# A change to a kernel

A Trainium2 kernel in raw Bass. Each change is traced through the code before it is run; then its result is given, and at the end why.

## The inputs

The reference program's inputs, by name, type and shape:

~~~text
x: float32 [32, 256, 256]
ctx_1024: float32 [32, 77, 256]
g_xattn: float32 [2]
g_ffn: float32 [2]
L0_xattn_Wq: float32 [256, 256]
L0_xattn_bq: float32 [256]
L0_xattn_Wkv: float32 [512, 256]
L0_xattn_bkv: float32 [512]
L0_xattn_Wo: float32 [256, 256]
L0_xattn_bo: float32 [256]
L0_ffn_w_freq_real: float32 [256, 256]
L0_ffn_w_freq_imag: float32 [256, 256]
L0_ffn_bias: float32 [256]
L1_xattn_wq: float32 [256, 256]
L1_xattn_wk: float32 [256, 256]
L1_xattn_wv: float32 [256, 256]
L1_xattn_wo: float32 [256, 256]
L1_xattn_rel_bias: float32 [32, 16]
L1_ffn_gate_w: float32 [8, 256]
L1_ffn_w_up: float32 [8, 512, 256]
L1_ffn_w_down: float32 [8, 256, 512]
L1_ffn_expert_bias: float32 [8]
~~~

## The kernel

This version passes the check below. Parts that the changes do not touch are left out, as marked.

~~~python
import math
from contextlib import ExitStack, contextmanager
import numpy as np
import concourse.bass as bass
from concourse import mybir
F32, F32R, BF16 = mybir.dt.float32, mybir.dt.float32r, mybir.dt.bfloat16
U32, I32 = mybir.dt.uint32, mybir.dt.int32
ALU, ACT, AX = mybir.AluOpType, mybir.ActivationFunctionType, mybir.AxisListType
P = 128
B, T, D = 32, 256, 256
S = 77
H, DH = 16, 16
G, HG = 2, 8
NC, NK = T // P, D // P
S0, S1 = 64, S - 64
NJ = HG // 2
MAIN, REST = HG * S0, HG * S1
KEYS = MAIN + REST
VW = DH + 1
GV = HG * VW
E, HID = 8, 512
NH = HID // P
TOK = B * T
PAIRS = B // 2
CAP = TOK + P
IDLE = E * CAP
NT = 2 * TOK // P + E
DEEP = 4
ROW = D + 1
EPS = 1e-5
LINE = T + S - 1
TURNS = ("t0", "a0", "t1", "t2", "a1", "t3")
def buckets(distance):
    nb, most = 16, 128
    rp = np.abs(distance)
    exact = nb // 2
    ratio = np.log(np.maximum(rp, 1).astype(np.float32) / np.float32(exact))
    large = exact + (ratio / np.float32(math.log(most / exact)) * np.float32(nb - exact)).astype(np.int32)
    return (distance > 0) * nb + np.where(rp < exact, rp, np.minimum(large, nb - 1))
# ... lines 40 to 49 left out
    before = p[:, None] < p[None, :]
# ... lines 51 to 61 left out
WQ, WK, WO = (WQ0, WQ1), (WK0, WK1), (WO0, WO1)
def build(nc, a, out):
    acc = out
    sorted_rows = nc.dram_tensor("sorted_rows", [IDLE + P, ROW], F32, kind="Internal").ap()
    bias_line = nc.dram_tensor("bias_line", [H, LINE], F32, kind="Internal").ap()
# ... lines 67 to 69 left out
    def sbuf(ctx, name, shape, dt=F32):
        return ctx.enter_context(nc.sbuf_tensor(name, shape, dt))
    with keep:
        sems = {}
        def sem(name):
            if name not in sems:
                sems[name] = keep.enter_context(nc.semaphore(name))
            return sems[name]
        bank = [keep.enter_context(nc.psum_tensor(f"bank{i}", [P, 512], F32)) for i in range(5, 8)]
        sc = keep.enter_context(nc.psum_tensor("scores", [P, 5, 512], F32))
        bankA, bankB, bankC = bank
# ... lines 81 to 87 left out
        w_hi = sb1("w_hi", [P, 9, NK, D], F32R)
        w_lo = sb1("w_lo", [P, 9, NK, D], F32R)
# ... lines 90 to 100 left out
        bq = sb1("bq", [P, G])
        bk = sb1("bk", [P, 2, G])
# ... lines 103 to 119 left out
        t_hi = [sb1(f"t_hi{u}", [P, NK, T], F32R) for u in range(2)]
        t_lo = [sb1(f"t_lo{u}", [P, NK, T], F32R) for u in range(2)]
        q_hi = [sb1(f"q_hi{u}", [P, G, T], F32R) for u in range(2)]
        q_lo = [sb1(f"q_lo{u}", [P, G, T], F32R) for u in range(2)]
        ctx = [sb1(f"ctx{u}", [P, NK, S]) for u in range(2)]
        c_hi = sb1("c_hi", [P, NK, 2, 2 * S0 + REST], F32R)
        c_lo = sb1("c_lo", [P, NK, 2, 2 * S0 + REST], F32R)
        SP = S + 1
# ... lines 128 to 176 left out
        WEIGHTS = ((WQ0, "wq0_t"), (WK0, "wk0_t"), (WO0, "wo0_t"), (WV0, "wv0_t"),
# ... lines 178 to 191 left out
        SMALL = 16 * 16
        TABLES = 16 * (2 + HG + 4 * NC)
        LINKS = 56
        TOKEN_BANKS = (2, 3, 0, 1)
        def view(t, offset, dims, part0=0, parts=P):
            row = t[:].ap[0][0]
            return bass.AP(t, part0 * row + offset, [[row, parts], *dims])
# ... lines 199 to 214 left out
        def passes(hi_a, lo_a, hi_b, lo_b):
            return ((hi_a, hi_b), (lo_a, hi_b), (hi_a, lo_b))
        def cols(t, l, u, g, tile):
            return t[:, l, u, g, tile * P:tile * P + (P if tile < NJ else REST)]
        def carrier(engine):
            engine.sem_inc(sem("carried"), 1)
        def num(t, per, more):
            return t[0] * per + (t[1] * per + more)
        def wait(engine, name, value):
            if not isinstance(value, int) or value > 0:
                engine.wait_ge(sem(name), value)
        def half(do, a, slots):
            def fill(slot):
                for stage, *args in slots.get(slot, ()):
                    do[stage](*args)
# ... lines 230 to 233 left out
            for n in range(1, 5):
                do["by_token"](*a, n)
            do["join_max"](*a)
            do["queries_low"](*a)
            fill(3)
            do["turn_max"](*a)
            fill(4)
            do["by_key"](*a, 0)
            fill(5)
            do["by_key"](*a, 1)
            fill(6)
            do["by_key"](*a, 2)
            fill(7)
            do["sums"](*a, 0, 0)
            do["sums"](*a, 0, 1)
            fill(8)
# ... lines 250 to 253 left out
        def steps(*parts):
            return {n: [step for part in parts for step in part.get(n, ())] for n in range(1, 11)}
        def ffn_steps(u, t, more):
            return {1: [("turn", "a0", u, t, False)], 2: [("turn_low", "a0", u, t)], 3: [("output", 0, u, t)], 4: [("norm", 1, u, t)],
                    6: [("turn", "t1", u, t, more), ("turn_low", "t1", u, t)], 7: [("ffn", u, t)], 8: [("norm", 2, u, t)],
                    9: [("turn", "t2", u, t, False), ("turn_low", "t2", u, t)]}
        def router_steps(u, t, more):
            return {1: [("turn", "a1", u, t, False)], 2: [("turn_low", "a1", u, t)], 3: [("output", 1, u, t)], 4: [("norm", 3, u, t)],
                    6: [("turn", "t3", u, t, more), ("turn_low", "t3", u, t)], 7: [("gate", u, t)], 8: [("choose", u, t)],
                    10: [("places", u, t), ("weigh", u, t), ("send", u, t)]}
        def start_steps(u, t):
            return {6: [("stats0", u, t)], 7: [("norm", 0, u, t)], 9: [("turn", "t0", u, t, False), ("turn_low", "t0", u, t)]}
        def spread_steps(l, u, t):
            return {4: [("spread", l, u, t, 0)], 5: [("spread", l, u, t, 1), ("spread", l, u, t, 2)], 6: [("spread", l, u, t, 3)]}
        def part1_order(do, fori):
            every = ("queries", "by_token", "join_max", "queries_low", "turn_max", "by_key", "sums", "turn", "turn_low", "output",
                     "norm", "ffn", "gate", "choose", "places", "stats0", "spread", "weigh", "send", "split_ctx", "keys", "values",
                     "values_rest", "loads", "load_x", "store_x")
            do = {name: do.get(name, lambda *args: None) for name in every}
            def first_half(t, *more):
                half(do, (0, t, 0), steps(*more, {4: [("values", 1, t)], 6: [("values_rest", 1, t)]}, spread_steps(0, 1, t), start_steps(1, t)))
            def second_half(t, more):
                n = (t[0], t[1] + 1)
                half(do, (1, t, 0), steps(ffn_steps(0, t, False), spread_steps(1, 0, t),
                                          {7: [("split_ctx", 0, n), ("split_ctx", 1, n)]} if more else {}))
            def third_half(t, more):
                n = (t[0], t[1] + 1)
                half(do, (0, t, 1), steps(ffn_steps(1, t, more), spread_steps(1, 1, t), {3: [("keys", 0, n)]} if more else {}))
            def fourth_half(t, more):
                n = (t[0], t[1] + 1)
                extra = (spread_steps(0, 0, n), {3: [("keys", 1, n)], 4: [("values", 0, n)], 6: [("values_rest", 0, n)]},
                         start_steps(0, n)) if more else ()
                half(do, (1, t, 1), steps(router_steps(0, t, more), *extra))
            start = (0, 0)
            do["loads"](start)
            for u in range(2):
                do["load_x"](u, start)
            for u in range(2):
                do["split_ctx"](u, start)
            for l in range(2):
                do["keys"](l, start)
            for n in range(4):
                do["spread"](0, 0, start, n)
            do["values"](0, start)
            do["values_rest"](0, start)
            do["stats0"](0, start)
            do["norm"](0, 0, start)
            do["turn"]("t0", 0, start, False)
            do["turn_low"]("t0", 0, start)
            first_half(start)
            with fori(0, PAIRS - 1) as it:
                t, n = (it, 0), (it, 1)
                do["loads"](n)
                second_half(t, True)
                third_half(t, True)
                do["load_x"](0, n)
                do["store_x"](0, t)
                fourth_half(t, True)
                do["load_x"](1, n)
                do["store_x"](1, t)
                first_half(n, router_steps(1, t, False))
            t = (PAIRS - 1, 0)
            second_half(t, False)
            third_half(t, False)
            do["store_x"](0, t)
            fourth_half(t, False)
            do["store_x"](1, t)
            for slot in router_steps(1, t, False).values():
                for stage, *args in slot:
                    do[stage](*args)
# ... lines 324 to 396 left out
            def loads(t):
                for u in range(2):
                    wait(sp, f"c_hi_ready{u}", num(t, 1, 0))
                    wait(sp, f"c_lo_ready{u}", num(t, 1, 0))
                    sp.dma_start(ctx[u][:], a["ctx_t"][bass.ds(num(t, 2, u), 1), :, :]
                                 .rearrange("b (k p) s -> p (b k) s", p=P)).then_inc(sem(f"ctx_in{u}"), 16)
            def load_x(u, t):
                wait(sp, f"x_added{u}", num(t, 3, 0))
                sp.dma_start(x[u][:], a["x_rows"][bass.ds(num(t, 2 * T, u * T), T), :]
                             .rearrange("(c p) d -> p c d", p=P)).then_inc(sem(f"x_in{u}"), 16)
            def store_x(u, t):
                sp.wait_ge(sem(f"x_added{u}"), num(t, 3, 3))
                sp.dma_start(acc[bass.ds(num(t, 2 * T, u * T), T), :].rearrange("(c p) d -> p c d", p=P), x_end[:])\
                  .then_inc(sem(f"x_out{u}"), 16)
# ... lines 411 to 426 left out
            def load(k, j):
                if j >= DEEP:
                    sp.wait_ge(sem("xe_used"), k * DEEP + (j - DEEP + 1))
                    sp.wait_ge(sem("ids_ready"), k * DEEP + (j - DEEP + 1))
                carrier(sp)
                row = sp.value_load(tile_table[0:1, bass.ds(k * DEEP + j, 1)], min_val=0, max_val=IDLE)
                sp.dma_start(xe[j % DEEP][:], sorted_rows[bass.ds(row, P), :]).then_inc(sem(f"xe_in{j % DEEP}"), 16)
# ... lines 434 to 439 left out
        def _(pool):
# ... lines 441 to 462 left out
            for e in range(2):
                for l in range(2):
                    for u in range(2):
                        pool.memset(view(vb, (l * 2 + u) * G * NJ * GV + e * VW + DH,
                                         [[NJ * GV, G], [GV + 2 * VW, NJ], [1, 1]], e * S0, S0), 1.0).then_inc(sem("v_ones"), 1)
                pool.wait_ge(sem("v_ones"), 4 * (e + 1))
            pool.wait_ge(sem("small_in"), SMALL)
            for l in range(2):
                for u in range(2):
                    for g in range(G):
                        pool.tensor_copy(vr[:, l, u, g, :, DH], head_of_rest[0:REST, :]).then_inc(sem("v_ones"), 1)
            def pow_var(s, u, t):
                pool.wait_ge(sem(f"var_ready{u}"), num(t, 4, s + 1))
                pool.tensor_tensor(rstd[u][:], var[u][:], half_power[:], ALU.pow).then_inc(sem(f"rstd_ready{u}"), 1)
            def norm(s, u, t):
                if s < 2:
                    pool.wait_ge(sem(f"xn_ready{u}"), num(t, 4, s + 1))
                    pool.tensor_tensor(x[u][:], x[u][:], (bo_row, ffn_row)[s][:, None, :].to_broadcast([P, NC, D]), ALU.add)\
                        .then_inc(sem(f"x_biased{u}"), 1)
            def spread(l, u, t, n):
                if n == 0:
                    pool.wait_ge(sem(f"k_hi_ready{l}"), num(t, 1, 1))
                    pool.wait_ge(sem(f"k_lo_ready{l}"), num(t, 1, 1))
                    wait(pool, f"sc_done{u}", num(t, 2 * (G + 1), (l - 1) * (G + 1)))
                to, k = ((kb_hi, k_hi), (kb_lo, k_lo))[n % 2]
                g = n // 2
# ... lines 489 to 491 left out
                pool.tensor_tensor(to[:, l, u, g, MAIN:KEYS].rearrange("p (h s) -> p h s", h=HG),
                                   k[:, l, g, u, None, S0:S].to_broadcast([P, HG, S1]), mask.to_broadcast([P, HG, S1]), ALU.mult)\
                    .then_inc(sem(f"kb_ready{l}{u}"), 1)
            def send(u, t):
                pool.wait_ge(sem(f"place_ready{u}"), num(t, 1, 1))
                pool.wait_ge(sem(f"routed_ready{u}"), num(t, 1, 1))
# ... lines 498 to 504 left out
            pool.wait_ge(sem("consts"), 9)
            pool.wait_ge(sem("setup_vec"), 1)
            part1_order({
                "stats0": lambda u, t: pow_var(0, u, t), "output": lambda l, u, t: pow_var(2 * l + 1, u, t),
                "ffn": lambda u, t: pow_var(2, u, t), "norm": norm, "spread": spread, "send": send,
            }, pool.Fori)
            pool.wait_ge(sem("ends_ready"), 1)
# ... lines 512 to 528 left out
        def _(act):
# ... lines 530 to 550 left out
            def split_ctx(u, t):
                act.wait_ge(sem(f"ctx_in{u}"), num(t, 16, 16))
                if u == 0:
                    wait(act, "v_done1", num(t, 2, 0))
                act.activation(c_hi[:, :, u, 0:2 * S0].rearrange("p k (e s) -> p k e s", e=2),
                               ctx[u][:, :, None, 0:S0].to_broadcast([P, NK, 2, S0]), ACT.Copy)
                act.activation(c_hi[:, :, u, 2 * S0:].rearrange("p k (h s) -> p k h s", h=HG),
                               ctx[u][:, :, None, S0:S].to_broadcast([P, NK, HG, S1]), ACT.Copy).then_inc(sem(f"c_hi_ready{u}"), 1)
            def keys(l, t):
                act.wait_ge(sem(f"k_done{l}"), num(t, 1, 1))
                for u in range(2):
                    wait(act, f"kb_ready{l}{u}", num(t, 4, 0))
                for g in range(G):
                    last = act.activation(k_hi[:, l, g].rearrange("p u s -> p (u s)"), bankC[:, g * 2 * SP:(g + 1) * 2 * SP],
                                          ACT.Identity, bias=bk[:, l, g:g + 1])
                last.then_inc(sem(f"k_hi_ready{l}"), 1)
            def turn(name, u, t, more):
                act.wait_ge(sem(f"turned{u}"), num(t, len(TURNS), TURNS.index(name) + 1))
                act.activation(t_hi[u][:].rearrange("p k t -> p (k t)"), bankC[:], ACT.Copy).then_inc(sem(f"t_hi_ready{u}"), 1)
            def queries(u, t, l):
                act.wait_ge(sem(f"q_done{u}"), num(t, 2, l + 1))
                for g in range(G):
                    last = act.activation(q_hi[u][:, g], bankA[:, g * T:(g + 1) * T], ACT.Identity,
                                          bias=bq[:, g:g + 1] if l == 0 else bk[:, 1, g:g + 1])
                last.then_inc(sem(f"q_hi_ready{u}"), 1)
            def turn_max(u, t, l):
                act.wait_ge(sem(f"mt_done{u}"), num(t, 2, l + 1))
                act.activation(neg_mx[u][:], sc[0:H, 0, 0:T], ACT.Copy, scale=-1.0).then_inc(sem(f"neg_mx_ready{u}"), 1)
            def by_key(u, t, l, g):
                scale = DH ** -0.5 if l == 0 else 1.0
                if g == 0:
                    wait(act, f"pvc_done{u}", num(t, 2 * NC, l * NC))
                act.wait_ge(sem(f"sc_done{u}"), num(t, 2 * (G + 1), l * (G + 1) + g + 1))
                if g < G:
                    act.activation(pr[u][:, g].rearrange("p j t -> p (j t)"), sc[:, 2 * g:2 * g + 2, :].rearrange("p b n -> p (b n)"),
                                   ACT.Exp, scale=scale).then_inc(sem(f"exp_done{u}"), 1)
                else:
                    act.activation(pr_rest[u][:].rearrange("p g t -> p (g t)"), sc[0:REST, 4, :], ACT.Exp, scale=scale)\
                        .then_inc(sem(f"exp_done{u}"), 1)
            def choose(u, t):
                act.wait_ge(sem(f"z_done{u}"), num(t, 1, 1))
                act.activation(es[u][:].rearrange("p c e -> p (c e)"), bankB[:, 0:NC * E], ACT.Exp, scale=-1.0)\
                    .then_inc(sem(f"es_ready{u}"), 1)
            def weigh(u, t):
                act.wait_ge(sem(f"weight_ready{u}"), num(t, 1, 1))
                wait(act, f"scattered{u}", num(t, 64, 0))
                for j in range(2):
                    for c in range(NC):
                        last = act.activation(routed[u][:, j, c, 0:D], xr[:, c, :], ACT.Copy, scale=weight[u][:, j, c:c + 1])
                last.then_inc(sem(f"routed_ready{u}"), 1)
            part1_order({"split_ctx": split_ctx, "keys": keys, "turn": turn, "queries": queries, "turn_max": turn_max,
                         "by_key": by_key, "choose": choose, "weigh": weigh}, act.Fori)
            for n in range(2 * E):
                act.wait_ge(sem(f"raw_in{n % 4}"), 16 * (n // 4 + 1))
                act.activation((up_hi, down_hi)[n % 2][:, n // 2], raw[n % 4][:], ACT.Copy).then_inc(sem("part_hi"), 1)
            def xt_part(k, j):
                act.wait_ge(sem("xe_used"), k * DEEP + (j + 1))
                act.activation(xt_hi[j % 2][:].rearrange("p k t -> p (k t)"), sc[:, j % 2, 0:D], ACT.Copy).then_inc(sem("xt_hi_ready"), 1)
            def up_part(k, j):
                act.wait_ge(sem("up_done"), k * DEEP + (j + 1))
                act.activation(relu[j % 2][:], sc[:, 2 + j % 2, :], ACT.Relu).then_inc(sem("relu_ready"), 1)
            def down_part(k, j):
                act.wait_ge(sem("down_done"), k * DEEP + (j + 1))
                if j >= DEEP:
                    act.wait_ge(sem("added"), k * (DEEP * 16) + (j + 1 - DEEP) * 16)
                act.activation(y[j % DEEP][:], (bankA, bankB)[j % 2][:, 0:D], ACT.Copy, scale=gates[:, 3:4]).then_inc(sem("y_ready"), 1)
            def ht_part(k, j):
                act.wait_ge(sem("ht_done"), k * DEEP + (j + 1))
                act.activation(ht_hi[j % 2][:].rearrange("p k t -> p (k t)"), bank_ht[j % 2], ACT.Copy).then_inc(sem("ht_hi_ready"), 1)
            in_order(act.Fori, up_part, xt_part, down_part, ht_part)
        @block.vector
        def _(dve):
            links = [0]
            def link(ins, t=(0, 0)):
                links[0] += 1
                ins.then_inc(sem("dve_link"), 1)
                dve.wait_ge(sem("dve_link"), links[0] if isinstance(t[0], int) else t[0] * LINKS + links[0])
# ... lines 628 to 651 left out
            dve.wait_ge(sem("w_hi_ready"), len(WEIGHTS) + 1)
            dve.tensor_tensor(w_lo[:, WF], wf_full, w_hi[:, WF], ALU.subtract).then_inc(sem("w_split"), 1)
            dve.wait_ge(sem("bias_hi_ready"), 2)
            dve.tensor_tensor(bias_lo[:, :, 0:NJ, :], bias_f[:].rearrange("p (g j) t -> p g j t", g=G), bias_hi[:, :, 0:NJ, :], ALU.subtract)
            dve.tensor_tensor(bias_lo[0:REST, :, NJ, :], bias_rest_f, bias_hi[0:REST, :, NJ, :], ALU.subtract).then_inc(sem("bias_lo_ready"), 1)
            dve.wait_ge(sem("bias_t_ready"), 2)
            dve.wait_ge(sem("bias_lo_ready"), 1)
            dve.wait_ge(sem("consts"), 9)
            dve.tensor_copy(half_dve[:], gates[:, 0:1]).then_inc(sem("setup_vec"), 1)
            dve.wait_ge(sem("v_ones"), 16)
            def split_ctx(u, t):
                dve.wait_ge(sem(f"c_hi_ready{u}"), num(t, 1, 1))
                dve.tensor_tensor(c_lo[:, :, u, 0:2 * S0].rearrange("p k (e s) -> p k e s", e=2),
                                  ctx[u][:, :, None, 0:S0].to_broadcast([P, NK, 2, S0]),
                                  c_hi[:, :, u, 0:2 * S0].rearrange("p k (e s) -> p k e s", e=2), ALU.subtract)
                dve.tensor_tensor(c_lo[:, :, u, 2 * S0:].rearrange("p k (h s) -> p k h s", h=HG),
                                  ctx[u][:, :, None, S0:S].to_broadcast([P, NK, HG, S1]),
                                  c_hi[:, :, u, 2 * S0:].rearrange("p k (h s) -> p k h s", h=HG), ALU.subtract)\
                   .then_inc(sem(f"c_lo_ready{u}"), 1)
            def keys(l, t):
                dve.wait_ge(sem(f"k_hi_ready{l}"), num(t, 1, 1))
                for g in range(G):
                    last = dve.scalar_tensor_tensor(
                        out=k_lo[:, l, g].rearrange("p u s -> p (u s)"), in0=bankC[:, g * 2 * SP:(g + 1) * 2 * SP],
                        scalar=bk[:, l, g:g + 1], in1=k_hi[:, l, g].rearrange("p u s -> p (u s)"), op0=ALU.add, op1=ALU.subtract)
                last.then_inc(sem(f"k_lo_ready{l}"), 1)
            def stats_of(s, u, t):
                rows = x_end if s == 3 else x[u]
                if s == 0:
                    dve.wait_ge(sem(f"x_in{u}"), num(t, 16, 16))
                for c in range(NC):
                    last = dve.bn_stats(stats[u][:, c], rows[:, c])
                link(last, t)
                carrier(dve)
                for c in range(NC):
                    last = dve.bn_aggr(mv[u][:, c], stats[u][:, c])
                link(last, t)
                dve.tensor_scalar(var[u][:], mv[u][:, :, 1], EPS, None, ALU.add).then_inc(sem(f"var_ready{u}"), 1)
            def norm(s, u, t):
                dve.wait_ge(sem(f"rstd_ready{u}"), num(t, 4, s + 1))
                if s == 3:
                    wait(dve, f"routed_ready{1 - u}", num(t, 1, u))
                rows, to = (x_end, xr) if s == 3 else (x[u], xn[u])
                for c in range(NC):
                    last = dve.tensor_scalar(to[:, c], rows[:, c], mv[u][:, c, 0:1], rstd[u][:, c:c + 1], ALU.subtract, ALU.mult)
                last.then_inc(sem(f"xn_ready{u}"), 1)
            def turn_low(name, u, t):
                dve.wait_ge(sem(f"t_hi_ready{u}"), num(t, len(TURNS), TURNS.index(name) + 1))
                dve.tensor_tensor(t_lo[u][:].rearrange("p k t -> p (k t)"), bankC[:],
                                  t_hi[u][:].rearrange("p k t -> p (k t)"), ALU.subtract).then_inc(sem(f"t_lo_ready{u}"), 1)
            def add_x(s, u, t):
                dve.wait_ge(sem(f"o_done{u}"), num(t, 3, s + 1))
                if s < 2:
                    dve.wait_ge(sem(f"x_biased{u}"), num(t, 2, s + 1))
                else:
                    wait(dve, f"x_out{1 - u}", num(t, 16, 16 * u))
                dve.tensor_tensor((x_end if s == 2 else x[u])[:].rearrange("p c d -> p (c d)"), x[u][:].rearrange("p c d -> p (c d)"),
                                  bankB[:], ALU.add).then_inc(sem(f"x_added{u}"), 1)
                dve.wait_ge(sem(f"x_added{u}"), num(t, 3, s + 1))
                stats_of(s + 1, u, t)
            def values(u, t):
                dve.wait_ge(sem(f"v_done{u}"), num(t, 2, 1))
                for l in range(2):
                    for e in range(2):
                        dst = view(vb, (l * 2 + u) * G * NJ * GV + e * VW, [[NJ * GV, G], [GV + 2 * VW, NJ], [1, DH]], e * S0, S0)
                        pat = [[P, G], [2 * DH, NJ], [1, DH]]
                        src = view(bankA, l * D + e * DH, pat, e * S0, S0)
                        if l == 0:
                            last = dve.tensor_tensor(dst, src, view(bv_row, e * DH, pat, e * S0, S0), ALU.add)
                        else:
                            last = dve.tensor_copy(dst, src)
                last.then_inc(sem(f"v_ready{u}"), 1)
            def values_rest(u, t):
                dve.wait_ge(sem(f"v_done{u}"), num(t, 2, 2))
                wait(dve, f"v_ready{1 - u}", num(t, 2, 2 * u))
                link(dve.tensor_tensor(v_tmp[:], bankA[0:REST, 0:D], bv_row[0:REST, :], ALU.add), t)
                for g in range(G):
                    mask = head_of_rest[0:REST, :, None].to_broadcast([REST, HG, DH])
                    dve.tensor_tensor(vr[:, 0, u, g, :, 0:DH], v_tmp[:, g * P:(g + 1) * P].rearrange("p (h d) -> p h d", h=HG), mask, ALU.mult)
                    last = dve.tensor_tensor(vr[:, 1, u, g, :, 0:DH], bankA[0:REST, D + g * P:D + (g + 1) * P].rearrange("p (h d) -> p h d", h=HG), mask, ALU.mult)
                last.then_inc(sem(f"v_ready{u}"), 1)
            def queries_low(u, t, l):
                dve.wait_ge(sem(f"q_hi_ready{u}"), num(t, 2, l + 1))
                for g in range(G):
                    last = dve.scalar_tensor_tensor(
                        out=q_lo[u][:, g], in0=bankA[:, g * T:(g + 1) * T], scalar=bq[:, g:g + 1] if l == 0 else bk[:, 1, g:g + 1],
                        in1=q_hi[u][:, g], op0=ALU.add, op1=ALU.subtract)
                last.then_inc(sem(f"q_lo_ready{u}"), 1)
            def by_token(u, t, l, n):
                dve.wait_ge(sem(f"m_done{u}"), num(t, 10, l * 5 + n + 1))
                if n < NC * G:
                    b = TOKEN_BANKS[n]
                    c, g = b // G, b % G
                    dve.tensor_reduce(mx[u][:, c, g * HG:(g + 1) * HG], sc[:, b, :].rearrange("p (h s) -> p h s", h=HG),
                                      AX.X, ALU.max).then_inc(sem(f"m_read{u}"), 1)
                else:
                    dve.tensor_reduce(mx_rest[:].rearrange("p c h -> p (c h)"), sc[:, 4, 0:NC * G * REST].rearrange("p (h s) -> p h s", s=S1),
                                      AX.X, ALU.max).then_inc(sem(f"m_read{u}"), 1)
            def join_max(u, t, l):
                dve.wait_ge(sem(f"m_read{u}"), num(t, 10, l * 5 + 5))
                dve.tensor_tensor(mx[u][:], mx[u][:], mx_rest[:], ALU.max).then_inc(sem(f"mx_ready{u}"), 1)
            def sums(u, t, l, c, g):
                if g == 0:
                    return
                o = sc[:, c, 0:H * VW].rearrange("p (h v) -> p h v", v=VW)
                dve.wait_ge(sem(f"pvc_done{u}"), num(t, 2 * NC, l * NC + c + 1))
                link(dve.reciprocal(rden[:, c], o[:, :, DH]), t)
                dve.tensor_tensor(xn[u][:, c].rearrange("p (h d) -> p h d", d=DH), o[:, :, 0:DH],
                                  rden[:, c, :, None].to_broadcast([P, H, DH]), ALU.mult).then_inc(sem(f"attn_ready{u}"), 1)
            def choose(u, t):
                dve.wait_ge(sem(f"es_ready{u}"), num(t, 1, 1))
# ... lines 763 to 770 left out
                for c in range(NC):
                    last = dve.max_index(top_i[:, c], top[:, c], biased[:, c])
                link(last, t)
                link(dve.tensor_copy(top_f[:], top_i[:, :, 0:2]), t)
                for j in range(2):
                    last = dve.tensor_tensor(hot[:, j], iota_e[:, None, :].to_broadcast([P, NC, E]),
                                             top_f[:, :, j:j + 1].to_broadcast([P, NC, E]), ALU.is_equal)
                link(last, t)
                wait(dve, f"ranks_done{1 - u}", num(t, 1, u))
                dve.tensor_tensor(hot_sum[:], hot[:, 0], hot[:, 1], ALU.add).then_inc(sem(f"hot_ready{u}"), 1)
                for j in range(2):
                    last = dve.tensor_tensor(hot_s[:, j], hot[:, j], score[:], ALU.mult)
                link(last, t)
                wait(dve, f"routed_ready{u}", num(t, 1, 0))
                wait(dve, f"scattered{u}", num(t, 64, 0))
                dve.tensor_reduce(weight[u][:], hot_s[:], AX.X, ALU.add).then_inc(sem(f"weight_ready{u}"), 1)
                for j in range(2):
                    last = dve.tensor_copy(routed[u][:, j, :, D], token_id[:])
# ... lines 789 to 804 left out
            def loop(start, end):
                before = links[0]
                with dve.Fori(start, end) as it:
                    yield it
                    assert links[0] - before == LINKS, links[0] - before
                links[0] = before + (end - start) * LINKS
            part1_order({
                "split_ctx": split_ctx, "keys": keys, "stats0": lambda u, t: stats_of(0, u, t), "norm": norm, "turn_low": turn_low,
                "output": lambda l, u, t: add_x(2 * l, u, t), "ffn": lambda u, t: add_x(1, u, t), "values": values,
                "values_rest": values_rest, "queries_low": queries_low, "by_token": by_token, "join_max": join_max, "sums": sums,
                "choose": choose, "places": places,
            }, loop)
            after = link
            after(dve.tensor_copy(tile_no[:], tile_table[:, 0:NT]))
# ... lines 819 to 850 left out
            def xt_part(k, j):
                dve.wait_ge(sem("xe_used"), k * DEEP + (j + 1))
                if j >= DEEP:
                    dve.wait_ge(sem("added"), k * (DEEP * 16) + (j + 1 - DEEP) * 16)
                dve.tensor_copy(ids[j % DEEP][:], xe[j % DEEP][:, D:ROW]).then_inc(sem("ids_ready"), 1)
                dve.wait_ge(sem("xt_hi_ready"), k * DEEP + (j + 1))
                dve.tensor_tensor(xt_lo[j % 2][:].rearrange("p k t -> p (k t)"), sc[:, j % 2, 0:D],
                                  xt_hi[j % 2][:].rearrange("p k t -> p (k t)"), ALU.subtract).then_inc(sem("xt_lo_ready"), 1)
            def up_part(k, j):
                dve.wait_ge(sem("relu_ready"), k * DEEP + (j + 1))
                dve.scalar_tensor_tensor(out=h[j % 2][:], in0=sc[:, 2 + j % 2, :], scalar=0.0, in1=relu[j % 2][:], op0=ALU.max, op1=ALU.mult)\
                   .then_inc(sem("h_ready"), 1)
            def ht_part(k, j):
                dve.wait_ge(sem("ht_hi_ready"), k * DEEP + (j + 1))
                dve.tensor_tensor(ht_lo[j % 2][:].rearrange("p k t -> p (k t)"), bank_ht[j % 2],
                                  ht_hi[j % 2][:].rearrange("p k t -> p (k t)"), ALU.subtract).then_inc(sem("ht_lo_ready"), 1)
            in_order(dve.Fori, up_part, xt_part, lambda k, j: None, ht_part)
        @block.tensor
        def _(pe):
            def product(dst, pairs):
                for n, (w, m) in enumerate(pairs):
                    last = pe.matmul(dst, w, m, start=n == 0, stop=n == len(pairs) - 1)
                return last
# ... lines 874 to 887 left out
            last.then_inc(sem("fft_done"), 1)
            def keys(l, t):
                for u in range(2):
                    pe.wait_ge(sem(f"c_hi_ready{u}"), num(t, 1, 1))
                    pe.wait_ge(sem(f"c_lo_ready{u}"), num(t, 1, 1))
                if l == 1:
                    pe.wait_ge(sem("k_lo_ready0"), num(t, 1, 1))
                for g in range(G):
                    part = slice(g * P, (g + 1) * P)
                    last = product(bankC[:, g * 2 * SP:(g + 1) * 2 * SP],
                                   [(w[:, WK[l], k, part], m[:, k, :, S0:S0 + SP]) for k in range(NK)
                                    for w, m in passes(w_hi, w_lo, c_hi, c_lo)])
                last.then_inc(sem(f"k_done{l}"), 1)
            def values(u, t):
                if u == 0:
                    wait(pe, "q_lo_ready1", num(t, 2, 0))
                else:
                    pe.wait_ge(sem("q_lo_ready0"), num(t, 2, 1))
                product(bankA[:], [(m[:, k, u, 0:P], w[:, WV0:WV0 + 2, k]) for k in range(NK)
                                   for m, w in passes(c_hi, c_lo, w_hi, w_lo)]).then_inc(sem(f"v_done{u}"), 1)
            def values_rest(u, t):
                pe.wait_ge(sem(f"v_ready{u}"), num(t, 2, 1))
                product(bankA[0:REST], [(m[:, k, u, P:P + REST], w[:, WV0:WV0 + 2, k]) for k in range(NK)
                                        for m, w in passes(c_hi, c_lo, w_hi, w_lo)]).then_inc(sem(f"v_done{u}"), 1)
            def turn(name, u, t, more):
                if name == "t0":
                    pe.wait_ge(sem("k_lo_ready1"), num(t, 1, 1))
                if more:
                    pe.wait_ge(sem(f"k_lo_ready{u ^ 1}"), num(t, 1, 2))
                if name[0] == "a":
                    pe.wait_ge(sem(f"attn_ready{u}"), num(t, 2 * NC, (int(name[1]) + 1) * NC))
                else:
                    pe.wait_ge(sem(f"xn_ready{u}"), num(t, 4, int(name[1]) + 1))
# ... lines 921 to 925 left out
            def turned(name, u, t):
                pe.wait_ge(sem(f"t_hi_ready{u}"), num(t, len(TURNS), TURNS.index(name) + 1))
                pe.wait_ge(sem(f"t_lo_ready{u}"), num(t, len(TURNS), TURNS.index(name) + 1))
            def rows_by(name, u, w, t):
                turned(name, u, t)
                for c in range(NC):
                    part = slice(c * P, (c + 1) * P)
                    last = product(bankB[:, c * D:(c + 1) * D],
                                   [(m[:, k, part], n[:, w, k]) for k in range(NK) for m, n in passes(t_hi[u], t_lo[u], w_hi, w_lo)])
                last.then_inc(sem(f"o_done{u}"), 1)
            def output(l, u, t):
                if (u, l) == (0, 0):
                    wait(pe, "place_ready1", num(t, 1, 0))
                if (u, l) == (1, 1):
                    pe.wait_ge(sem("place_ready0"), num(t, 1, 1))
                rows_by(f"a{l}", u, WO[l], t)
            def ffn(u, t):
                rows_by("t1", u, WF, t)
            def queries(u, t, l):
                turned(f"t{2 * l}", u, t)
                if l == 0:
                    pe.wait_ge(sem(f"v_ready{u}"), num(t, 2, 2))
                for g in range(G):
                    part = slice(g * P, (g + 1) * P)
                    last = product(bankA[:, g * T:(g + 1) * T],
                                   [(w[:, WQ[l], k, part], m[:, k]) for k in range(NK) for w, m in passes(w_hi, w_lo, t_hi[u], t_lo[u])])
                last.then_inc(sem(f"q_done{u}"), 1)
            def by_token(u, t, l, n):
                if n == 0:
                    pe.wait_ge(sem(f"q_hi_ready{u}"), num(t, 2, l + 1))
                    pe.wait_ge(sem(f"kb_ready{l}{u}"), num(t, 4, 4))
                if n == 2:
                    wait(pe, f"attn_ready{1 - u}", num(t, 2 * NC, (l + u) * NC))
                for b in (TOKEN_BANKS[n],) if n < NC * G else range(NC * G):
                    c, g = b // G, b % G
                    dst, cut = (sc[:, b], slice(0, MAIN)) if n < NC * G else (sc[:, 4, b * REST:(b + 1) * REST], slice(MAIN, KEYS))
                    pairs = [(q_hi[u][:, g, c * P:(c + 1) * P], kb_hi[:, l, u, g, cut])]
                    if l == 1:
                        pairs.append((ident_b[:], bias_t[:, c, g, cut]))
                    last = product(dst, pairs)
                last.then_inc(sem(f"m_done{u}"), 1)
            def turn_max(u, t, l):
                pe.wait_ge(sem(f"mx_ready{u}"), num(t, 2, l + 1))
                for c in range(NC):
                    last = pe.transpose(sc[0:H, 0, c * P:(c + 1) * P], mx[u][:, c], ident[:])
                last.then_inc(sem(f"mt_done{u}"), 1)
            def by_key(u, t, l, g):
                if g == 0:
                    pe.wait_ge(sem(f"neg_mx_ready{u}"), num(t, 2, l + 1))
                    pe.wait_ge(sem(f"q_lo_ready{u}"), num(t, 2, l + 1))
                for gg, j in [(g, j) for j in range(NJ)] if g < G else [(n, NJ) for n in range(G)]:
                    rows = P if j < NJ else REST
                    dst = sc[:, 2 * gg + j // 2, (j % 2) * T:(j % 2 + 1) * T] if j < NJ else sc[0:REST, 4, gg * T:(gg + 1) * T]
                    pairs = [(k_, q_[:, gg]) for k_, q_ in passes(cols(kb_hi, l, u, gg, j), cols(kb_lo, l, u, gg, j), q_hi[u], q_lo[u])]
                    pairs.append((expand[:, gg, j * P:j * P + rows], neg_mx[u][:]))
                    if l == 1:
                        pairs += [(ident_r[0:rows, 0:rows], b_[0:rows, gg, j]) for b_ in (bias_hi, bias_lo)]
                    last = product(dst, pairs)
                last.then_inc(sem(f"sc_done{u}"), 1)
            def sums(u, t, l, c, g):
                if (c, g) == (0, 0):
                    pe.wait_ge(sem(f"exp_done{u}"), num(t, 2 * (G + 1), (l + 1) * (G + 1)))
# ... lines 988 to 995 left out
            def gate(u, t):
                turned("t3", u, t)
                for c in range(NC):
                    part = slice(c * P, (c + 1) * P)
                    last = product(bankB[:, c * E:(c + 1) * E],
                                   [(m[:, k, part], n[:, k]) for k in range(NK) for m, n in passes(t_hi[u], t_lo[u], wg_hi, wg_lo)])
                last.then_inc(sem(f"z_done{u}"), 1)
            def places(u, t):
                pe.wait_ge(sem(f"hot_ready{u}"), num(t, 1, 1))
                flat = hot_sum[:].rearrange("p c e -> p (c e)")
                pe.matmul(bankB[:, 0:NC * E], before_b[:], flat, start=True, stop=True)
                pe.matmul(bankB[:, NC * E:2 * NC * E], ones_b[:], flat, start=True, stop=True).then_inc(sem(f"ranks_done{u}"), 1)
# ... lines 1008 to 1017 left out
            def expert_of(k, j):
                return pe.value_load(tile_table[0:1, bass.ds(k * DEEP + (j + NT), 1)], min_val=0, max_val=E - 1)
            def x_turn(k, j):
                pe.wait_ge(sem(f"xe_in{j % DEEP}"), k * 16 + (j // DEEP + 1) * 16)
                for n in range(NK):
                    last = pe.transpose(sc[:, j % 2, n * P:(n + 1) * P], xe[j % DEEP][:, n * P:(n + 1) * P], ident[:])
                last.then_inc(sem("xe_used"), 1)
            next_expert = {}
            def up(k, j):
                e = next_expert.pop(j) if j in next_expert else expert_of(k, j)
                pe.wait_ge(sem("xt_hi_ready"), k * DEEP + (j + 1))
                pe.wait_ge(sem("xt_lo_ready"), k * DEEP + (j + 1))
                product(sc[:, 2 + j % 2], [(m[:, n], w.rearrange("p e n -> p (e n)")[:, bass.ds(e * (NK * HID) + n * HID, HID)]) for n in range(NK)
                                           for m, w in passes(xt_hi[j % 2], xt_lo[j % 2], up_hi[:], up_lo[:])]).then_inc(sem("up_done"), 1)
            def h_turn(k, j):
                if j != 2 * DEEP - 1 or not isinstance(k, int):
                    next_expert[j + 1] = expert_of(k, j + 1)
                pe.wait_ge(sem("h_ready"), k * DEEP + (j + 1))
                for n in range(NH):
                    last = pe.transpose(bank_ht[j % 2][:, n * P:(n + 1) * P], h[j % 2][:, n * P:(n + 1) * P], ident[:])
                last.then_inc(sem("ht_done"), 1)
# ... lines 1039 to 1048 left out
_CONSTANTS = constants()
def kernel(**inputs):
# ... lines 1051 to 1066 left out
    aps = {k: nc.dram_tensor(k, v.shape, mybir.dt.from_np(v.dtype), kind="ExternalInput").ap() for k, v in arrays.items()}
    out = nc.dram_tensor("out", [TOK + P, D], F32, kind="ExternalOutput").ap()
# ... lines 1069 to 1072 left out
~~~

## The check

Each version is built for the chip and then run in the instruction-level simulator with its race detector on. The run must end, and the outputs must be finite and agree with the reference within bounds. A version can fail by a data race, a semaphore race, a deadlock, NaN or inf, wrong values, a read of memory that it has not written, or a refusal by the build. The simulator fills memory that was never written with NaN and refuses most reads of bytes that still belong to an earlier tile. The race detector takes semaphore waits and drains, with what follows from them, as order. Queue order serves between TensorE's matmuls and transposes, except in the row-tile case below; on another engine it does not order a compute instruction's write after an earlier compute instruction's read, whatever the distance. It also counts as data races, when nothing orders them, two engines on one PSUM bank and 32-partition quadrant, reads included; two matmuls from different row tiles of one tiling mode into one bank and quadrant; and two Pool instructions in which different Q7 cores both read or both write the same 16 partitions, the cores being counted from each operand's start partition. A wait on an engine's compute instruction covers its earlier compute instructions. Most reads of SBUF or PSUM bytes last written under another tensor's name are refused, padding included.

## Change 1, to the kernel above

~~~diff
--- before.py
+++ after.py
@@ -192,7 +192,7 @@
         SMALL = 16 * 16
         TABLES = 16 * (2 + HG + 4 * NC)
         LINKS = 56
-        TOKEN_BANKS = (2, 3, 0, 1)
+        TOKEN_BANKS = (2, 0, 3, 1)
         def view(t, offset, dims, part0=0, parts=P):
             row = t[:].ap[0][0]
             return bass.AP(t, part0 * row + offset, [[row, parts], *dims])
@@ -234,15 +234,19 @@
             for n in range(1, 5):
                 do["by_token"](*a, n)
             do["join_max"](*a)
-            do["queries_low"](*a)
+            do["queries_low"](*a, 0)
             fill(3)
+            do["queries_low"](*a, 1)
             do["turn_max"](*a)
             fill(4)
             do["by_key"](*a, 0)
+            do["exp"](*a, 0)
             fill(5)
             do["by_key"](*a, 1)
             fill(6)
+            do["exp"](*a, 1)
             do["by_key"](*a, 2)
+            do["exp"](*a, 2)
             fill(7)
             do["sums"](*a, 0, 0)
             do["sums"](*a, 0, 1)
@@ -255,19 +259,19 @@
             return {n: [step for part in parts for step in part.get(n, ())] for n in range(1, 11)}
         def ffn_steps(u, t, more):
             return {1: [("turn", "a0", u, t, False)], 2: [("turn_low", "a0", u, t)], 3: [("output", 0, u, t)], 4: [("norm", 1, u, t)],
-                    6: [("turn", "t1", u, t, more), ("turn_low", "t1", u, t)], 7: [("ffn", u, t)], 8: [("norm", 2, u, t)],
+                    6: [("turn", "t1", u, t, more)], 7: [("turn_low", "t1", u, t), ("ffn", u, t)], 8: [("norm", 2, u, t)],
                     9: [("turn", "t2", u, t, False), ("turn_low", "t2", u, t)]}
         def router_steps(u, t, more):
             return {1: [("turn", "a1", u, t, False)], 2: [("turn_low", "a1", u, t)], 3: [("output", 1, u, t)], 4: [("norm", 3, u, t)],
-                    6: [("turn", "t3", u, t, more), ("turn_low", "t3", u, t)], 7: [("gate", u, t)], 8: [("choose", u, t)],
-                    10: [("places", u, t), ("weigh", u, t), ("send", u, t)]}
+                    5: [("turn", "t3", u, t, more)], 6: [("turn_low", "t3", u, t), ("gate", u, t)], 7: [("choose", u, t)],
+                    9: [("weights", u, t)], 10: [("places", u, t), ("weigh", u, t), ("send", u, t)]}
         def start_steps(u, t):
-            return {6: [("stats0", u, t)], 7: [("norm", 0, u, t)], 9: [("turn", "t0", u, t, False), ("turn_low", "t0", u, t)]}
+            return {5: [("stats0", u, t)], 6: [("norm", 0, u, t)], 7: [("turn", "t0", u, t, False)], 8: [("turn_low", "t0", u, t)]}
         def spread_steps(l, u, t):
             return {4: [("spread", l, u, t, 0)], 5: [("spread", l, u, t, 1), ("spread", l, u, t, 2)], 6: [("spread", l, u, t, 3)]}
         def part1_order(do, fori):
-            every = ("queries", "by_token", "join_max", "queries_low", "turn_max", "by_key", "sums", "turn", "turn_low", "output",
-                     "norm", "ffn", "gate", "choose", "places", "stats0", "spread", "weigh", "send", "split_ctx", "keys", "values",
+            every = ("queries", "by_token", "join_max", "queries_low", "turn_max", "by_key", "exp", "sums", "turn", "turn_low", "output",
+                     "norm", "ffn", "gate", "choose", "weights", "places", "stats0", "spread", "weigh", "send", "split_ctx", "keys", "values",
                      "values_rest", "loads", "load_x", "store_x")
             do = {name: do.get(name, lambda *args: None) for name in every}
             def first_half(t, *more):
@@ -471,6 +475,15 @@
                 for u in range(2):
                     for g in range(G):
                         pool.tensor_copy(vr[:, l, u, g, :, DH], head_of_rest[0:REST, :]).then_inc(sem("v_ones"), 1)
+            def split_ctx(u, t):
+                pool.wait_ge(sem(f"c_hi_ready{u}"), num(t, 1, 1))
+                pool.tensor_tensor(c_lo[:, :, u, 0:2 * S0].rearrange("p k (e s) -> p k e s", e=2),
+                                  ctx[u][:, :, None, 0:S0].to_broadcast([P, NK, 2, S0]),
+                                  c_hi[:, :, u, 0:2 * S0].rearrange("p k (e s) -> p k e s", e=2), ALU.subtract)
+                pool.tensor_tensor(c_lo[:, :, u, 2 * S0:].rearrange("p k (h s) -> p k h s", h=HG),
+                                  ctx[u][:, :, None, S0:S].to_broadcast([P, NK, HG, S1]),
+                                  c_hi[:, :, u, 2 * S0:].rearrange("p k (h s) -> p k h s", h=HG), ALU.subtract)\
+                   .then_inc(sem(f"c_lo_ready{u}"), 1)
             def pow_var(s, u, t):
                 pool.wait_ge(sem(f"var_ready{u}"), num(t, 4, s + 1))
                 pool.tensor_tensor(rstd[u][:], var[u][:], half_power[:], ALU.pow).then_inc(sem(f"rstd_ready{u}"), 1)
@@ -505,7 +518,7 @@
             pool.wait_ge(sem("consts"), 9)
             pool.wait_ge(sem("setup_vec"), 1)
             part1_order({
-                "stats0": lambda u, t: pow_var(0, u, t), "output": lambda l, u, t: pow_var(2 * l + 1, u, t),
+                "split_ctx": split_ctx, "stats0": lambda u, t: pow_var(0, u, t), "output": lambda l, u, t: pow_var(2 * l + 1, u, t),
                 "ffn": lambda u, t: pow_var(2, u, t), "norm": norm, "spread": spread, "send": send,
             }, pool.Fori)
             pool.wait_ge(sem("ends_ready"), 1)
@@ -568,15 +581,14 @@
                 act.wait_ge(sem(f"turned{u}"), num(t, len(TURNS), TURNS.index(name) + 1))
                 act.activation(t_hi[u][:].rearrange("p k t -> p (k t)"), bankC[:], ACT.Copy).then_inc(sem(f"t_hi_ready{u}"), 1)
             def queries(u, t, l):
-                act.wait_ge(sem(f"q_done{u}"), num(t, 2, l + 1))
                 for g in range(G):
-                    last = act.activation(q_hi[u][:, g], bankA[:, g * T:(g + 1) * T], ACT.Identity,
-                                          bias=bq[:, g:g + 1] if l == 0 else bk[:, 1, g:g + 1])
-                last.then_inc(sem(f"q_hi_ready{u}"), 1)
+                    act.wait_ge(sem(f"q_done{u}"), num(t, 2 * G, l * G + g + 1))
+                    act.activation(q_hi[u][:, g], bankA[:, g * T:(g + 1) * T], ACT.Identity,
+                                   bias=bq[:, g:g + 1] if l == 0 else bk[:, 1, g:g + 1]).then_inc(sem(f"q_hi_ready{u}"), 1)
             def turn_max(u, t, l):
                 act.wait_ge(sem(f"mt_done{u}"), num(t, 2, l + 1))
                 act.activation(neg_mx[u][:], sc[0:H, 0, 0:T], ACT.Copy, scale=-1.0).then_inc(sem(f"neg_mx_ready{u}"), 1)
-            def by_key(u, t, l, g):
+            def exp(u, t, l, g):
                 scale = DH ** -0.5 if l == 0 else 1.0
                 if g == 0:
                     wait(act, f"pvc_done{u}", num(t, 2 * NC, l * NC))
@@ -599,7 +611,7 @@
                         last = act.activation(routed[u][:, j, c, 0:D], xr[:, c, :], ACT.Copy, scale=weight[u][:, j, c:c + 1])
                 last.then_inc(sem(f"routed_ready{u}"), 1)
             part1_order({"split_ctx": split_ctx, "keys": keys, "turn": turn, "queries": queries, "turn_max": turn_max,
-                         "by_key": by_key, "choose": choose, "weigh": weigh}, act.Fori)
+                         "exp": exp, "choose": choose, "weigh": weigh}, act.Fori)
             for n in range(2 * E):
                 act.wait_ge(sem(f"raw_in{n % 4}"), 16 * (n // 4 + 1))
                 act.activation((up_hi, down_hi)[n % 2][:, n // 2], raw[n % 4][:], ACT.Copy).then_inc(sem("part_hi"), 1)
@@ -659,15 +671,6 @@
             dve.wait_ge(sem("consts"), 9)
             dve.tensor_copy(half_dve[:], gates[:, 0:1]).then_inc(sem("setup_vec"), 1)
             dve.wait_ge(sem("v_ones"), 16)
-            def split_ctx(u, t):
-                dve.wait_ge(sem(f"c_hi_ready{u}"), num(t, 1, 1))
-                dve.tensor_tensor(c_lo[:, :, u, 0:2 * S0].rearrange("p k (e s) -> p k e s", e=2),
-                                  ctx[u][:, :, None, 0:S0].to_broadcast([P, NK, 2, S0]),
-                                  c_hi[:, :, u, 0:2 * S0].rearrange("p k (e s) -> p k e s", e=2), ALU.subtract)
-                dve.tensor_tensor(c_lo[:, :, u, 2 * S0:].rearrange("p k (h s) -> p k h s", h=HG),
-                                  ctx[u][:, :, None, S0:S].to_broadcast([P, NK, HG, S1]),
-                                  c_hi[:, :, u, 2 * S0:].rearrange("p k (h s) -> p k h s", h=HG), ALU.subtract)\
-                   .then_inc(sem(f"c_lo_ready{u}"), 1)
             def keys(l, t):
                 dve.wait_ge(sem(f"k_hi_ready{l}"), num(t, 1, 1))
                 for g in range(G):
@@ -730,13 +733,11 @@
                     dve.tensor_tensor(vr[:, 0, u, g, :, 0:DH], v_tmp[:, g * P:(g + 1) * P].rearrange("p (h d) -> p h d", h=HG), mask, ALU.mult)
                     last = dve.tensor_tensor(vr[:, 1, u, g, :, 0:DH], bankA[0:REST, D + g * P:D + (g + 1) * P].rearrange("p (h d) -> p h d", h=HG), mask, ALU.mult)
                 last.then_inc(sem(f"v_ready{u}"), 1)
-            def queries_low(u, t, l):
-                dve.wait_ge(sem(f"q_hi_ready{u}"), num(t, 2, l + 1))
-                for g in range(G):
-                    last = dve.scalar_tensor_tensor(
-                        out=q_lo[u][:, g], in0=bankA[:, g * T:(g + 1) * T], scalar=bq[:, g:g + 1] if l == 0 else bk[:, 1, g:g + 1],
-                        in1=q_hi[u][:, g], op0=ALU.add, op1=ALU.subtract)
-                last.then_inc(sem(f"q_lo_ready{u}"), 1)
+            def queries_low(u, t, l, g):
+                dve.wait_ge(sem(f"q_hi_ready{u}"), num(t, 2 * G, l * G + g + 1))
+                dve.scalar_tensor_tensor(
+                    out=q_lo[u][:, g], in0=bankA[:, g * T:(g + 1) * T], scalar=bq[:, g:g + 1] if l == 0 else bk[:, 1, g:g + 1],
+                    in1=q_hi[u][:, g], op0=ALU.add, op1=ALU.subtract).then_inc(sem(f"q_lo_ready{u}"), 1)
             def by_token(u, t, l, n):
                 dve.wait_ge(sem(f"m_done{u}"), num(t, 10, l * 5 + n + 1))
                 if n < NC * G:
@@ -771,6 +772,7 @@
                 for c in range(NC):
                     last = dve.max_index(top_i[:, c], top[:, c], biased[:, c])
                 link(last, t)
+            def weights(u, t):
                 link(dve.tensor_copy(top_f[:], top_i[:, :, 0:2]), t)
                 for j in range(2):
                     last = dve.tensor_tensor(hot[:, j], iota_e[:, None, :].to_broadcast([P, NC, E]),
@@ -809,10 +811,10 @@
                     assert links[0] - before == LINKS, links[0] - before
                 links[0] = before + (end - start) * LINKS
             part1_order({
-                "split_ctx": split_ctx, "keys": keys, "stats0": lambda u, t: stats_of(0, u, t), "norm": norm, "turn_low": turn_low,
+                "keys": keys, "stats0": lambda u, t: stats_of(0, u, t), "norm": norm, "turn_low": turn_low,
                 "output": lambda l, u, t: add_x(2 * l, u, t), "ffn": lambda u, t: add_x(1, u, t), "values": values,
                 "values_rest": values_rest, "queries_low": queries_low, "by_token": by_token, "join_max": join_max, "sums": sums,
-                "choose": choose, "places": places,
+                "choose": choose, "weights": weights, "places": places,
             }, loop)
             after = link
             after(dve.tensor_copy(tile_no[:], tile_table[:, 0:NT]))
@@ -900,9 +902,9 @@
                 last.then_inc(sem(f"k_done{l}"), 1)
             def values(u, t):
                 if u == 0:
-                    wait(pe, "q_lo_ready1", num(t, 2, 0))
+                    wait(pe, "q_lo_ready1", num(t, 2 * G, 0))
                 else:
-                    pe.wait_ge(sem("q_lo_ready0"), num(t, 2, 1))
+                    pe.wait_ge(sem("q_lo_ready0"), num(t, 2 * G, G))
                 product(bankA[:], [(m[:, k, u, 0:P], w[:, WV0:WV0 + 2, k]) for k in range(NK)
                                    for m, w in passes(c_hi, c_lo, w_hi, w_lo)]).then_inc(sem(f"v_done{u}"), 1)
             def values_rest(u, t):
@@ -947,15 +949,16 @@
                     pe.wait_ge(sem(f"v_ready{u}"), num(t, 2, 2))
                 for g in range(G):
                     part = slice(g * P, (g + 1) * P)
-                    last = product(bankA[:, g * T:(g + 1) * T],
-                                   [(w[:, WQ[l], k, part], m[:, k]) for k in range(NK) for w, m in passes(w_hi, w_lo, t_hi[u], t_lo[u])])
-                last.then_inc(sem(f"q_done{u}"), 1)
+                    product(bankA[:, g * T:(g + 1) * T],
+                            [(w[:, WQ[l], k, part], m[:, k]) for k in range(NK) for w, m in passes(w_hi, w_lo, t_hi[u], t_lo[u])])\
+                        .then_inc(sem(f"q_done{u}"), 1)
             def by_token(u, t, l, n):
                 if n == 0:
-                    pe.wait_ge(sem(f"q_hi_ready{u}"), num(t, 2, l + 1))
                     pe.wait_ge(sem(f"kb_ready{l}{u}"), num(t, 4, 4))
-                if n == 2:
-                    wait(pe, f"attn_ready{1 - u}", num(t, 2 * NC, (l + u) * NC))
+                if n in (0, 2):
+                    pe.wait_ge(sem(f"q_hi_ready{u}"), num(t, 2 * G, l * G + n // 2 + 1))
+                if n in (1, 3):
+                    wait(pe, f"attn_ready{1 - u}", num(t, 2 * NC, (l + u) * NC - (n == 1)))
                 for b in (TOKEN_BANKS[n],) if n < NC * G else range(NC * G):
                     c, g = b // G, b % G
                     dst, cut = (sc[:, b], slice(0, MAIN)) if n < NC * G else (sc[:, 4, b * REST:(b + 1) * REST], slice(MAIN, KEYS))
@@ -972,7 +975,8 @@
             def by_key(u, t, l, g):
                 if g == 0:
                     pe.wait_ge(sem(f"neg_mx_ready{u}"), num(t, 2, l + 1))
-                    pe.wait_ge(sem(f"q_lo_ready{u}"), num(t, 2, l + 1))
+                if g < G:
+                    pe.wait_ge(sem(f"q_lo_ready{u}"), num(t, 2 * G, l * G + g + 1))
                 for gg, j in [(g, j) for j in range(NJ)] if g < G else [(n, NJ) for n in range(G)]:
                     rows = P if j < NJ else REST
                     dst = sc[:, 2 * gg + j // 2, (j % 2) * T:(j % 2 + 1) * T] if j < NJ else sc[0:REST, 4, gg * T:(gg + 1) * T]
~~~

### Trace

1. The diff, in order.
 - `TOKEN_BANKS` becomes `(2, 0, 3, 1)`: order of `sc` banks in `by_token`.
 - `half`: `queries_low` is split per `g` around `fill(3)`; ACT's `by_key` becomes `exp`, with `exp` 1 after `fill(6)`.
 - Step tables: `turn_low` t1 to slot 7; the router's t3 to slots 5 and 6, `gate` 6, `choose` 7, new `weights` 9; the start steps to slots 5 to 8.
 - `split_ctx` low part moves from DVE to Pool: `c_lo`, `ctx`, `c_hi`, `c_lo_ready{u}`.
 - ACT `queries`: one wait and one increment per `g`: `q_done{u}`, `q_hi_ready{u}`, `bankA`, `q_hi`.
 - DVE `queries_low`: one `g` per call: `q_lo_ready{u}`, `bankA`, `q_lo`.
 - DVE `choose` splits into `choose` and `weights`.
 - PE `values`: waits rescaled to `2 * G`. PE `queries`: increments `q_done` after each `g`.
 - PE `by_token`: `q_hi_ready` waits at n 0 and 2, `attn_ready` at n 1 and 3. PE `by_key`: `q_lo_ready` per `g`.

2. `TOKEN_BANKS`. With `c, g = b // G, b % G`, bank 2 is (1,0), bank 0 is (0,0), bank 3 is (1,1) and bank 1 is (0,1). So n = 0, 1 use g = 0 and n = 2, 3 use g = 1. Does each n wait for its own `q_hi`? `l * G + n // 2 + 1` gives l*2+1 at n = 0 and l*2+2 at n = 2. Those are ACT's increments for g = 0 and g = 1, in its order. The last n, 4, comes after both. Closed.

3. Can `by_token` overwrite banks 0 and 1 while DVE still reads the earlier half's sums there? DVE reads `sc[:, c, 0:H * VW]`, with an `attn_ready` increment per c. n = 1 (bank 0) waits for (l+u)*2 - 1, and n = 3 (bank 1) for (l+u)*2. At (u,l) = (1,0) that is 1 and 2 of `attn_ready0`: c = 0, then c = 1. At (0,0) of the first pair the values are -1 and 0, which `wait` skips. At (0,0) of pair it+1 they are it*4+3 and it*4+4. Banks 2 to 4 were last read by `exp`, and PE waited for `exp_done` in `sums`. Closed.

4. `queries` on PE. The destination is `bankA[:, g * T:(g + 1) * T]` with T = 256. `bankA` is `[P, 512]` F32, 2048 bytes per partition, which is one PSUM bank. So g = 0 fills columns 0 to 255 and g = 1 columns 256 to 511 of the same bank, on all 128 partitions.
 The new line is `.then_inc(sem(f"q_done{u}"), 1)` after each `g`. First trip, u = 0, t = (0,0), l = 0: PE finishes g = 0, `q_done0` becomes 1, and PE goes on to the g = 1 product: NK = 2 times 3 passes, six matmuls of 256 columns. No `wait_ge` stands between the two products.
 ACT: `act.wait_ge(sem(f"q_done{u}"), num(t, 2 * G, l * G + g + 1))` is 1 for g = 0. It then reads `bankA[:, 0:256]`.

5. Is ACT's read of g = 0 ordered against PE's g = 1 matmuls? ACT's only tie to this call is `q_done0 >= 1`, the increment on the last g = 0 matmul. The g = 1 matmuls follow that. In the other direction PE would have to wait on `q_hi_ready0 >= 1` before g = 1, but the first such wait is in `by_token` n = 0, after both products. Nothing orders the two.
 Do disjoint columns help? The Trainium skill's PSUM page says that TensorE writing and ScalarE reading one bank in one 32-partition quadrant collide even at disjoint columns, and that the guard belongs per bank and quadrant. The check counts this as a data race, reads included. The old code waited for `last.then_inc` after both `g`, which kept the engines apart. This suspicion stands, and it recurs at every `queries` call.

6. Does DVE's read for g = 0 also meet ACT's read for g = 1 in `bankA`? `queries_low(…, 0)` comes after `by_token` 1 to 4 on DVE. Those wait on `m_done` for n = 2, which PE reaches only after `q_hi_ready` for g = 1. ACT has therefore finished both reads, and this pair is ordered.

7. `values` reuse of `bankA`: for u = 1, `q_lo_ready0` at t*4+2 means both `g` of l = 0; for u = 0, `q_lo_ready1` at t*4 means all four of the previous pair. DVE issues `queries_low` g = 1 after `fill(3)`, and PE's `values` is in slot 4. Before it DVE only needs `o_done` or keys from slot 3, which PE issues without needing q_lo. No cycle.

8. PE `by_key` for g = 0 waits l*2+1, for g = 1 l*2+2. g = 2 reads both `q_lo` halves after the g = 1 wait. `exp` 1 after `fill(6)` feeds only `sums`, later. Closed.

9. `split_ctx` on Pool: operands are SBUF tensors only, so Pool's lack of PSUM access does not matter. It waits on `c_hi_ready{u}`, which follows ACT's wait on `ctx_in{u}`. Reuse of `c_lo`: ACT's wait on `v_done1` at u = 0 precedes both increments in ACT order, so PE's earlier reads are done. `loads` still waits on `c_lo_ready{u}`. Closed.

10. `choose` and `weights`: the links are moved, not added or dropped, so the `LINKS` count of 56 keeps its total. `top_i` is written before a `link` in `choose`, and no other user's `choose` comes between slots 7 and 9.

11. Moved slots: the router's norm is in slot 4, t3 in 5, `turn_low` and `gate` in 6, `choose` in 7, each after its producer. With `more`, t3 waits on `k_lo_ready1` from slot 3. The start turn t0 is in slot 7, after t3's `turn_low` in 6. Part of `turn` (lines 921 to 925) is left out and not judged here.

12. Weighing: no cycle and no illegal operand was found in the printed lines. The certain fault is step 5. From the first `queries`, PE's g = 1 matmuls and ACT's g = 0 read use one bank and the same quadrants with no order in either direction. It does not depend on any schedule, since no semaphore separates them. The forecast is a data race reported on `bankA`.

Verdict before the run: it fails with a data race (chance of passing: 3 in 100).

### Result

The version failed with a data race.

~~~text
PsumBankConflict: PSUM bank conflict (core 0): Activation READ(bank5) and the earlier PE WRITE(bank5) both use PSUM bank 0, partitions 0-31, and nothing orders them: the earlier instruction is PE instruction #77 and engine Activation is only synchronized with PE instructions through #71.
Prior Instruction I-2559 :  PE Matmult out=[dt.float32@bank5_set+256:[[512, 128], [1, 256]]] in=[dt.float32r@t_lo0_set+256:[[512, 128], [1, 256]], dt.float32r@w_hi_set+384:[[4608, 128], [1, 128]]] start_tensor_calc=False stop_tensor_calc=True tile_size=(128, 128) tile_position=(0, 0)  update:S[q_done0]++1
Current Instruction I-800 : ACT Activation wait:S[q_done0]>=1 out=[dt.float32r@q_hi0_set:[[512, 128], [1, 256]]] in=[dt.float32@bank5_set:[[512, 128], [1, 256]], dt.float32@bq_set:[[2, 128], [1, 1]], 1, 0] func=ActivationFunctionType.Identity  update:S[q_hi_ready0]++1
~~~

## Trying a fix

Step 5 found this fault. Bank5 is `bankA`: the PE write at `bank5_set+256` is instruction #77, a g = 1 matmul, while ACT's read at column 0 waits only for `q_done0` >= 1, synchronizing it through #71. ACT must wait for both products; other `bankA` readers already do.

~~~diff
--- before.py
+++ after.py
@@ -582,6 +582,6 @@
                 act.activation(t_hi[u][:].rearrange("p k t -> p (k t)"), bankC[:], ACT.Copy).then_inc(sem(f"t_hi_ready{u}"), 1)
             def queries(u, t, l):
+                act.wait_ge(sem(f"q_done{u}"), num(t, 2 * G, (l + 1) * G))
                 for g in range(G):
-                    act.wait_ge(sem(f"q_done{u}"), num(t, 2 * G, l * G + g + 1))
                     act.activation(q_hi[u][:, g], bankA[:, g * T:(g + 1) * T], ACT.Identity,
                                    bias=bq[:, g:g + 1] if l == 0 else bk[:, 1, g:g + 1]).then_inc(sem(f"q_hi_ready{u}"), 1)
~~~

ACT now starts reading `bankA` only after `q_done{u}` counts both products, 2 for l = 0 and 4 for l = 1 in each pair. The wait adds no cycle, because PE issues both products without waiting on ACT in between. `q_hi_ready` keeps its per-g counts, and DVE's reads follow both ACT reads through `m_done`. The remaining risk is a fault hidden so far in the moved slots, `split_ctx` on Pool, or the left-out part of `turn`. Chance of passing: 82 in 100.

The patched version passed the check.

The run shows that the later count is enough; it is not the only order that would serve, since PE could instead wait for ACT's g = 0 read before its g = 1 product. It tests no moved step or the Pool `split_ctx` alone, and the patched version was not run on a chip. The patch cures the fault and gives up only the overlap of ACT's g = 0 read with PE's g = 1 product. "other `bankA` readers already do" is indirect for `queries_low` at g = 0, whose order comes through `m_done`. No printed place needs the same mend.

## Why change 1 failed

The rule that decides is in the check and on the Trainium skill's PSUM page: engines are kept apart by bank and quadrant, so a count for one column range does not free that range. Before the change, one increment after both products and one ACT wait for it protected `bankA`.

A chip would be harmed when the accesses overlap (not run): that page measured `PSUM_COLLISION` and wrong read data for a TensorE write against a ScalarE read, disjoint columns included.

The trace in hindsight. Step 5 decided it, from step 4's reading of the increment after each `g`.

Step 7 is false where it says "DVE only needs `o_done` or keys from slot 3": in slot 3 `add_x` also waits on `x_biased` for s = 0, on `x_out` for s = 2, and on its own `x_added` and links. Its finding of no cycle agrees with the patched version, which keeps those waits and passed.

The pass also agrees with steps 3, 8, 9 and 10 for the simulator, since those edits remain in the patched version. Step 11 left the unprinted part of `turn` unjudged, and said so. No second fault showed.

To carry over. When one completion increment on a PSUM product is split into one per column range, check whether the ranges share a bank and quadrant. If they do, every matmul into that bank and quadrant must be ordered against the read: either the reader waits for the last matmul that nothing holds back, or the next matmul waits for the read. A wait for the matmul of the reader's own columns alone is not enough.
